# A change to a kernel

A Trainium2 kernel in raw Bass. Each change is traced through the code before it is run; then its result is given, and at the end why.

## The inputs

The reference program's inputs, by name, type and shape:

~~~text
x: float32 [64, 64, 256]
ctx_512: float32 [64, 64, 64]
L0_xattn_q_norm_w: float32 [256]
L0_xattn_k_norm_w: float32 [64]
L0_xattn_w_out: float32 [256, 256]
L0_ffn_input_ids: int32 [4, 128]
L0_ffn_gate_w: float32 [16, 256]
L0_ffn_gate_b: float32 [16]
L0_ffn_W1: float32 [16, 176, 256]
L0_ffn_W3: float32 [16, 176, 256]
L0_ffn_W2: float32 [16, 256, 176]
L0_ffn_Ws1: float32 [176, 256]
L0_ffn_Ws3: float32 [176, 256]
L0_ffn_Ws2: float32 [256, 176]
~~~

## The kernel

This version passes the check below. Parts that the changes do not touch are left out, as marked.

~~~python
import concourse.bass as bass
from concourse import mybir
from contextlib import ExitStack
RC = {"desc": 0, "tri": 16, "ia": 144, "ib": 160, "rev": 168, "tile": 200, "pos": 232, "blk": 240, "sel": 248}
def xattn_moe_kernel(
    nc: bass.Bass,
    x: bass.AP,
    ctx: bass.AP,
    wq_norm: bass.AP,
    wk_norm: bass.AP,
    w_out: bass.AP,
    gate_w: bass.AP,
    gate_b: bass.AP,
    w13: bass.AP,
    w2: bass.AP,
    ws13: bass.AP,
    ws2: bass.AP,
    const_rope: bass.AP,
    const_attn: bass.AP,
    const_pick: bass.AP,
    const_route: bass.AP,
    out: bass.AP,
):
    f32, bf16, i32 = mybir.dt.float32, mybir.dt.bfloat16, mybir.dt.int32
    ALU = mybir.AluOpType
    ACT = mybir.ActivationFunctionType
    AX = mybir.AxisListType
    P = 128
    TOK, D = x.shape
    TILES = TOK // P
    S = 64
    G, NH, NL, HD = 4, 2, 2, 16
    KV = G * HD
    E = gate_b.shape[-1]
    CAP = 128
    I2 = w13.shape[-1]
    I = I2 // 2
    IA, IB = 112, I - 112
    LN_EPS = 1e-5
    RMS_EPS = 1e-5
    FAR = 8192.0
    BLOCKS = TOK // 512
    LATE = 3
    WRING = 4
    with ExitStack() as ctx_all:
        def keep(stack, name, shape, dt):
            return stack.enter_context(nc.sbuf_tensor(name, shape, dt))
        def sem(name):
            return ctx_all.enter_context(nc.semaphore(name))
        z_rows = nc.dram_tensor("z_rows", [TOK, D], f32).ap()
        X = keep(ctx_all, "X", [P, TILES, D], f32)
        ZT = keep(ctx_all, "ZT", [P, 2, TOK], f32)
        ident = keep(ctx_all, "ident", [P, P], f32)
        GW = keep(ctx_all, "GW", [P, 2, 32], f32)
# ... lines 55 to 58 left out
        C = keep(at, "C", [P, TILES, KV], f32)
# ... lines 60 to 68 left out
        WO = keep(at, "WO", [P, NL, D], f32)
# ... lines 70 to 78 left out
        XH = keep(at, "XH", [P, 2, 2, D], f32)
        KH = keep(at, "KH", [P, 2, 2, P], f32)
        rp = keep(at, "rp", [P, 2, 3 * P], f32)
        QKT = keep(at, "QKT", [P, 2, 3, P], f32)
        KBD = keep(at, "KBD", [P, 2, 2, G * S], f32)
        QA = keep(at, "QA", [P, 2, NH, 2, P], bf16)
        KA = keep(at, "KA", [P, 2, 2, G * S], bf16)
        MX = keep(at, "MX", [P, 2, 16], bf16)
        MM = keep(at, "MM", [80, 2, P], bf16)
        PT = keep(at, "PT", [P, 2, NH, 2, 2, P], f32)
        VBD = keep(at, "VBD", [P, 2, 2, 2, 2, HD], f32)
        logsum = keep(at, "logsum", [P, 2 * P], f32)
        rsum = keep(at, "rsum", [P, 2 * P], f32)
        OT = keep(at, "OT", [P, 2, NL, 2, S], f32)
        Z = keep(at, "Z", [P, 2, D], f32)
        at.close()
        ff = ctx_all.enter_context(ExitStack())
        GA = keep(ff, "GA", [P, 2, 512], f32)
        UA = keep(ff, "UA", [P, 2, 512], f32)
        H = keep(ff, "H", [P, 2, 2, 512], f32)
        DS = keep(ff, "DS", [P, 2, 2, 512], f32)
        OUTB = keep(ff, "OUTB", [P, 2, 2, 512], f32)
        LS = keep(ff, "LS", [P, 2, 512], f32)
        GB = keep(ff, "GB", [P, E], f32)
        RW = [keep(ff, f"RW{i}", [P, TILES * E], f32) for i in range(7)]
        RS = [keep(ff, f"RS{i}", [P, TILES], f32) for i in range(4)]
        MB = keep(ff, "MB", [P, TILES * E], bf16)
# ... lines 106 to 110 left out
        HT = TILES // 4
        HN = HT * 2
        NV = 5
        OA = keep(ff, "OA", [P, 2, HN, 16, 8], bf16)
        OBE = keep(ff, "OBE", [P, HN, 8, 8], bf16)
        OBV = keep(ff, "OBV", [P, 2, HN, NV, 64], bf16)
# ... lines 117 to 129 left out
        XG = keep(ff, "XG", [P, WRING, D], f32)
        XE = keep(ff, "XE", [P, 2, 2, P], f32)
        SE = keep(ff, "SE", [P, 2, 2, P], f32)
        HE = keep(ff, "HE", [P, 2, 2, P], f32)
        YE = keep(ff, "YE", [P, WRING, D], f32)
        PS = ctx_all.enter_context(nc.psum_tensor("PS", [P, 8, 512], f32))
        B = [PS[:, i, :] for i in range(8)]
        plain_ps, swap_ps, max_ps, sc_ps, pv_ps, mix_ps = B[0], B[1], (B[2], B[3]), (B[4], B[5]), B[6], B[7]
        mixb = mix_ps[:, 256:320].bitcast(bf16)
        x_in = [sem(f"x_in{i}") for i in range(4)]
        rope_in, attc_in, wout_in, ws_in, rc_in = (sem(n) for n in ("rope_in", "attc_in", "wout_in", "ws_in", "rc_in"))
        v_in = [sem(f"v_in{i}") for i in range(2)]
        zero_done, setup_pool = sem("zero_done"), sem("setup_pool")
        const_b, tables = sem("const_b"), sem("tables")
        stats_done, aggr_done, var_done = sem("stats_done"), sem("aggr_done"), sem("var_done")
        veps_done = sem("veps_done")
        rstd_done, xhat_done, khat_done = sem("rstd_done"), sem("xhat_done"), sem("khat_done")
        shift_done, swap_done = sem("shift_done"), sem("swap_done")
        qk_transposed, roped, qkt_done = sem("qk_transposed"), sem("roped"), sem("qkt_done")
        kbd_done = [sem(f"kbd_done{b}") for b in range(2)]
        ka_done, qa_done, max_scored, max_done = sem("ka_done"), sem("qa_done"), sem("max_scored"), sem("max_done")
        max_transposed, mm_done, scored, probs_done = sem("max_transposed"), sem("mm_done"), sem("scored"), sem("probs_done")
        pv_done, log_done, rsum_done, ot_done = sem("pv_done"), sem("log_done"), sem("rsum_done"), sem("ot_done")
        projected, x1_done, z_stats, z_aggr, z_var = sem("projected"), sem("x1_done"), sem("z_stats"), sem("z_aggr"), sem("z_var")
        z_done, z_transposed, zt_done = sem("z_done"), sem("z_transposed"), sem("zt_done")
        z_stored = [sem(f"z_stored{i}") for i in range(2)]
        def after(eng, s, n):
            if not isinstance(n, int) or n > 0:
                eng.wait_ge(s, n)
        FIRST, LOOP0, LOOP1, LAST = -2, 8, 30, TILES + 7
        X_CHUNKS = [(0, 1), (1, 4), (4, 8), (8, TILES)]
        def pipeline(eng, body):
            for t in range(FIRST, LOOP0):
                body(t, t % 2, t // 2)
            with eng.Fori(0, (LOOP1 - LOOP0) // 2) as i:
                for p in range(2):
                    body(i * 2 + (LOOP0 + p), p, i + LOOP0 // 2)
            for t in range(LOOP1, LAST):
                body(t, t % 2, t // 2)
        def active(t, lag):
            return not isinstance(t, int) or 0 <= t - lag < TILES
        def x_loaded(eng, t, lag):
            if isinstance(t, int):
                for c, (lo, _) in enumerate(X_CHUNKS):
                    if t - lag == lo:
                        eng.wait_ge(x_in[c], 32)
        def key_blocks(eng, u, q, b):
            eng.wait_ge(qkt_done, u + 1)
            after(eng, scored, u - 1)
            after(eng, ka_done, u - 1)
            eng.tensor_tensor(KBD[:, q, b, :].rearrange("p (g k) -> p g k", g=G),
                              QKT[:, q, NL, b * S:(b + 1) * S].unsqueeze(1).to_broadcast([P, G, S]),
                              kmask[:, :].unsqueeze(2).to_broadcast([P, G, S]), ALU.mult).then_inc(kbd_done[b], 1)
        xe_ps, ge_ps, ye_bank = (B[6], B[7]), (B[5], B[0]), (B[1], B[2])
        block = ctx_all.enter_context(nc.Block())
        lg_done, ls_done, lt_done, l_done = sem("lg_done"), sem("ls_done"), sem("lt_done"), sem("l_done")
        rt = sem("rt")
        exp_done, ln_done, sqrt_done = sem("exp_done"), sem("ln_done"), sem("sqrt_done")
        mask_done, prefix_done, cnt_done = sem("mask_done"), sem("prefix_done"), sem("cnt_done")
        hot_done, dispatched, lay_done, listed, lists_done = (
            sem("hot_done"), sem("dispatched"), sem("lay_done"), sem("listed"), sem("lists_done"))
        gu_done, silu_done, h_done, dn_done, dn_copied, res_done, late_res_done = (
            sem("gu_done"), sem("silu_done"), sem("h_done"), sem("dn_done"), sem("dn_copied"), sem("res_done"),
            sem("late_res_done"))
        res_stored = [sem(f"res_stored{i}") for i in range(2)]
        w_in = [sem(f"w_in{i}") for i in range(WRING)]
        xg_in = [sem(f"xg_in{i}") for i in range(WRING)]
        xe_t, xe_done, ge_done, se_done, he_done, ye_ps, ye_done = (
            sem("xe_t"), sem("xe_done"), sem("ge_done"), sem("se_done"), sem("he_done"), sem("ye_ps"), sem("ye_done"))
        added = sem("added")
        ctx_v = ctx.rearrange("(n k) (gp g2 d) -> n k gp g2 d", k=S, gp=2, g2=2)
        @block.sync
        def _(sp):
            x_v = x.rearrange("(n p) c -> p n c", p=P)
            c_v = ctx.rearrange("(n p) c -> p n c", p=P)
            def load_x(c):
                lo, hi = X_CHUNKS[c]
                sp.dma_start(C[:, lo:hi, :], c_v[:, lo:hi, :]).then_inc(x_in[c], 16)
                sp.dma_start(X[:, lo:hi, :], x_v[:, lo:hi, :]).then_inc(x_in[c], 16)
            load_x(0)
            sp.dma_start(ident[:, :], const_rope[:, 0:P]).then_inc(rope_in, 16)
            sp.dma_start(ropec[:, :, :], const_rope[:, P:3 * P].rearrange("p (a b) -> p a b", a=2)).then_inc(rope_in, 16)
            sp.dma_start(kmask[:, :], const_rope[:, 3 * P:3 * P + G]).then_inc(rope_in, 16)
            sp.dma_start(wqn[:, :, :], wq_norm).then_inc(rope_in, 16)
            sp.dma_start(wkn[:, :], wk_norm).then_inc(rope_in, 16)
            load_x(1)
            sp.dma_start(attc[:, :], const_attn).then_inc(attc_in, 16)
            sp.dma_start(pickf[:, :], const_pick).then_inc(attc_in, 16)
            load_x(2)
            sp.dma_start(WO[:, :, :], w_out).then_inc(wout_in, 16)
            load_x(3)
            sp.dma_start(rc[:, :], const_route).then_inc(rc_in, 16)
            sp.dma_start(WS13[:, :, :], ws13).then_inc(ws_in, 16)
            sp.dma_start(WS2[0:IA, 0, :], ws2[0:IA, :]).then_inc(ws_in, 16)
            sp.dma_start(WS2[0:IB, 1, :], ws2[IA:I, :]).then_inc(ws_in, 16)
            sp.dma_start(GW[:, :, 0:E], gate_w).then_inc(ws_in, 16)
            def body(t, p, i2):
                if active(t, 2):
                    u, q = t - 2, p
                    if isinstance(t, int) and t == 2:
                        sp.wait_ge(zero_done, 1)
                    after(sp, pv_done, u - 1)
                    for g2 in range(2):
                        for b in range(2):
                            sp.dma_start(VBD[g2 * S:(g2 + 1) * S, q, b, :, g2, :],
                                         ctx_v[u * 2 + b, :, :, g2, :]).then_inc(v_in[q], 16)
                if active(t, 6):
                    u, q = t - 6, p
                    sp.wait_ge(z_done, u + 1)
                    sp.dma_start(z_rows[bass.ds(u * P, P), :] if not isinstance(u, int) else z_rows[u * P:(u + 1) * P, :],
                                 Z[:, q, :]).then_inc(z_stored[q], 16)
            pipeline(sp, body)
            sp.wait_ge(zt_done, TILES)
            sp.wait_ge(z_stored[0], 16 * (TILES // 2))
            sp.wait_ge(z_stored[1], 16 * (TILES // 2))
            sp.dma_start(GB[:, :], gate_b.to_broadcast([P, E])).then_inc(rc_in, 16)
            def load_w(e, r):
                sp.dma_start(W13[:, r, :, :], w13[e, :, :, :]).then_inc(w_in[r], 16)
                sp.dma_start(W2[0:IA, r, 0, :], w2[e, 0:IA, :]).then_inc(w_in[r], 16)
                sp.dma_start(W2[0:IB, r, 1, :], w2[e, IA:I, :]).then_inc(w_in[r], 16)
            for e in range(WRING):
                load_w(e, e)
            out_v = out.rearrange("(n j p) c -> n p j c", j=2, p=P)
            def store_res(n, k):
                sp.dma_start(out_v[n * 2 + k, :, :, :], OUTB[:, 0, k, :].rearrange("p (j c) -> p j c", j=2)).then_inc(res_stored[k], 16)
            with sp.Fori(0, BLOCKS - LATE) as n:
                for k in range(2):
                    sp.wait_ge(res_done, n * 2 + (k + 1))
                    store_res(n, k)
            for n in range(LATE):
                for k in range(2):
                    sp.wait_ge(late_res_done, n * 2 + (k + 1))
                    store_res(BLOCKS - LATE + n, k)
            with sp.Fori(0, E // WRING - 1) as n:
                for r in range(WRING):
                    sp.wait_ge(ye_ps, n * WRING + (r + 1))
                    load_w(n * WRING + (WRING + r), r)
        @block.gpsimd
        def _(pool):
            pool.memset(VBD[:, :, :, :, :, :], 0.0).then_inc(zero_done, 1)
            pool.memset(GW[:, :, E:2 * E], 0.0).then_inc(zero_done, 1)
            pool.memset(neghalf[:, :], -0.5).then_inc(setup_pool, 1)
            pool.memset(zero[:, :], 0.0).then_inc(setup_pool, 1)
            pool.wait_ge(setup_pool, 2)
            def body(t, p, i2):
                if active(t, 1):
                    key_blocks(pool, t - 1, (p + 1) % 2, 1)
                if active(t, -1):
                    u, q = t + 1, (p + 1) % 2
                    pool.wait_ge(xhat_done, u + 1)
                    after(pool, qk_transposed, u - 1)
                    xs = XH[:, q, 0, :].rearrange("p (n h d) -> p n h d", h=2, d=8)
                    hs = XH[:, q, 1, :].rearrange("p (n h d) -> p n h d", h=2, d=8)
                    for h in range(2):
                        pool.tensor_tensor(hs[:, :, 1 - h, :], xs[:, :, h, :], zero[:, :].unsqueeze(1).to_broadcast([P, 16, 8]), ALU.add).then_inc(swap_done, 1)
                lo = 0 if active(t, -2) else 2
                hi = 3 if active(t, 6) else 2
                if lo < hi:
                    q = (p + 1) % 2
                    if lo == 0:
                        pool.wait_ge(var_done, (t + 3) * 3)
                    if hi == 3:
                        pool.wait_ge(z_var, (t - 5) * 2)
                    after(pool, z_done, t - 7)
                    pool.tensor_tensor(rstd[:, q, lo:hi], var_in[:, q, lo:hi], neghalf[:, lo:hi], ALU.pow).then_inc(rstd_done, 1)
                    pool.wait_ge(rstd_done, t + 3)
                    pool.tensor_tensor(shift[:, q, lo:hi], negmean[:, q, lo:hi], rstd[:, q, lo:hi], ALU.mult).then_inc(shift_done, 1)
                if active(t, 0):
                    u, q = t, p
                    pool.wait_ge(roped, (u + 1) * 2)
                    after(pool, scored, u - 1)
                    after(pool, qa_done, (u - 1) * 2)
                    after(pool, kbd_done[0], u - 1)
                    pool.tensor_tensor(QKT[:, q, :, :].rearrange("p a b -> p (a b)"), rp[:, 0, :], rp[:, 1, :], ALU.add).then_inc(qkt_done, 1)
            pipeline(pool, body)
            def block_h(m, q):
                pool.wait_ge(silu_done, m * 4 + 4)
                after(pool, dn_done, m - 1)
                pool.tensor_tensor(H[0:IA, q, 0, :], GA[0:IA, 0, :], UA[0:IA, 0, :], ALU.mult).then_inc(h_done, 1)
                pool.tensor_tensor(H[0:IB, q, 1, :], GA[0:IB, 1, :], UA[0:IB, 1, :], ALU.mult).then_inc(h_done, 1)
            def block_res(m, first):
                for k in range(2):
                    pool.wait_ge(dn_copied, m * 2 + (k + 1))
                    if not first:
                        pool.wait_ge(res_stored[k], m * 16)
                    pool.tensor_tensor(OUTB[:, 0, k, :].rearrange("p (j c) -> p j c", j=2),
                                       DS[:, 0, k, :].rearrange("p (j c) -> p j c", j=2),
                                       X[:, bass.ds(m * 4 + 2 * k, 2), :] if not isinstance(m, int) else X[:, m * 4 + 2 * k:m * 4 + 2 * k + 2, :],
                                       ALU.add).then_inc(res_done, 1)
            pool.wait_ge(zt_done, TILES)
            for k in range(2):
                pool.wait_ge(z_stored[k], 16 * (TILES // 2))
            block_h(0, 0)
            block_h(1, 1)
            block_res(0, True)
            with pool.Fori(0, BLOCKS // 2 - 2) as n:
                for k in range(2):
                    block_h(n * 2 + (2 + k), k)
                    block_res(n * 2 + (1 + k), False)
            def gather(e):
                if e >= WRING:
                    pool.wait_ge(xe_t, e - WRING + 1)
                pool.indirect_dma_start(out=XG[:, e % WRING, :], out_offset=None, in_=z_rows,
                                        in_offset=bass.IndirectOffsetOnAxis(ap=idx[:, e:e + 1], axis=0)).then_inc(xg_in[e % WRING], 16)
            pool.wait_ge(lists_done, 2)
            pool.wait_ge(z_stored[0], 16 * (TILES // 2))
            pool.wait_ge(z_stored[1], 16 * (TILES // 2))
            for e in range(WRING):
                gather(e)
            block_h(BLOCKS - 2, 0)
            block_h(BLOCKS - 1, 1)
            gather(WRING)
            for k in range(2):
                pool.wait_ge(res_stored[k], 16 * BLOCKS)
            for e in range(E):
                if e and WRING + e < E:
                    gather(WRING + e)
                pool.wait_ge(ye_done, e + 1)
                if e:
                    pool.wait_ge(added, 16 * e)
                pool.indirect_dma_start(out=out, out_offset=bass.IndirectOffsetOnAxis(ap=idx[:, e:e + 1], axis=0),
                                        in_=YE[:, e % WRING, :], in_offset=None, compute_op=ALU.add).then_inc(added, 16)
            pool.wait_ge(added, 16 * E)
        @block.scalar
        def _(act):
            nc.scalar.preload_act_table_set("natural_log_exp_and_others")
            def constants():
                act.wait_ge(rope_in, 80)
                act.activation(identb[:, :], ident[:, :], ACT.Copy).then_inc(const_b, 1)
                act.wait_ge(attc_in, 32)
                act.activation(pick[:, :, :].rearrange("p a b -> p (a b)"), pickf[:, :], ACT.Copy).then_inc(const_b, 1)
                for q in range(2):
                    for b in range(2):
                        act.activation(KA[S:P, q, b, :], attc[S:P, 0:256], ACT.Copy).then_inc(const_b, 1)
                        for nh in range(NH):
                            act.activation(QA[S:P, q, nh, b, :], attc[S:P, 256:384], ACT.Copy).then_inc(const_b, 1)
                    act.activation(MM[0:S, q, :], attc[0:S, 384:512], ACT.Copy).then_inc(const_b, 1)
            def body(t, p, i2):
                if active(t, -1):
                    u, q = t + 1, (p + 1) % 2
                    act.wait_ge(shift_done, t + 2)
                    after(act, qk_transposed, u - 1)
                    after(act, swap_done, (u - 1) * 2)
                    act.activation(XH[:, q, 0, :], X[:, u, :], ACT.Identity, bias=shift[:, p, 0:1], scale=rstd[:, p, 0:1]).then_inc(xhat_done, 1)
                if isinstance(t, int) and t == 0:
                    constants()
                if active(t, 2):
                    u, q = t - 2, p
                    act.wait_ge(max_transposed, u + 1)
                    after(act, scored, u - 1)
                    act.activation(MM[S:S + 16, q, :], mixb[0:16, :], ACT.Copy, scale=-1.0).then_inc(mm_done, 1)
                if active(t, 7):
                    u = t - 7
                    act.wait_ge(z_transposed, u + 1)
                    zt = ZT[:, :, bass.ds(u * P, P)] if not isinstance(u, int) else ZT[:, :, u * P:(u + 1) * P]
                    act.activation(zt, mix_ps[:, 0:2 * P].rearrange("p (a b) -> p a b", a=2), ACT.Copy).then_inc(zt_done, 1)
                if active(t, 1):
# ... lines 387 to 391 left out
                if active(t, 6):
                    u, q = t - 6, p
                    act.wait_ge(shift_done, t + 3)
                    after(act, z_transposed, u - 1)
                    if not isinstance(u, int):
                        act.wait_ge(z_stored[q], (i2 - 3) * 16)
                    elif u >= 2:
                        act.wait_ge(z_stored[q], 16 * (u // 2))
                    act.activation(Z[:, q, :], X[:, u, :], ACT.Identity, bias=shift[:, 1 - q, 2:3], scale=rstd[:, 1 - q, 2:3]).then_inc(z_done, 1)
# ... lines 401 to 428 left out
            def block_silu(m, bank=0):
                act.wait_ge(gu_done, m * 3 + 3)
                after(act, h_done, m * 2)
                act.activation(GA[0:IA, 0, :], B[bank][0:IA, :], ACT.Silu).then_inc(silu_done, 1)
                act.activation(UA[0:IA, 0, :], B[bank + 1][0:IA, :], ACT.Copy).then_inc(silu_done, 1)
                act.activation(GA[0:IB, 1, :], B[bank + 2][0:IB, :], ACT.Silu).then_inc(silu_done, 1)
                act.activation(UA[0:IB, 1, :], B[bank + 2][IB:2 * IB, :], ACT.Copy).then_inc(silu_done, 1)
            def block_dn(m):
                act.wait_ge(dn_done, m + 1)
                after(act, res_done, m * 2)
                for k in range(2):
                    act.activation(DS[:, 0, k, :], B[3 + k][:, :], ACT.Copy).then_inc(dn_copied, 1)
# ... lines 441 to 444 left out
            block_dn(0)
            with act.Fori(0, BLOCKS // 2 - 2) as n:
                for k in range(2):
                    block_silu(n * 2 + (2 + k))
                    block_dn(n * 2 + (1 + k))
            block_silu(BLOCKS - 2)
            block_silu(BLOCKS - 1)
            with act.Fori(0, E // WRING) as n:
                for r in range(WRING):
# ... lines 454 to 458 left out
        def _(pe):
            pe.wait_ge(rope_in, 80)
            def body(t, p, i2):
# ... lines 462 to 471 left out
                def score(nh):
                    u, q = t - 2, p
                    rows = slice(nh * S, (nh + 1) * S)
                    for b in range(2):
                        for gp in range(2):
                            col = (b * 2 + gp) * P
                            pe.matmul(sc_ps[nh][:, col:col + P], KBD[rows, q, b, gp * P:(gp + 1) * P],
                                      QKT[rows, q, 0:NL, b * S:(b + 1) * S], start=(b == 0 and gp == 0), stop=False,
                                      skip_group_check=True)
                if active(t, 2):
                    after(pe, probs_done, t - 2)
                    score(0)
                if (active(t, 7) or active(t, 2)) and active(t, 5):
                    after(pe, x1_done, t - 4)
                if active(t, 7):
# ... lines 487 to 505 left out
                if active(t, 1):
                    u, q = t - 1, (p + 1) % 2
                    if isinstance(t, int) and u == 0:
                        pe.wait_ge(const_b, 16)
                    pe.wait_ge(ka_done, u + 1)
# ... lines 511 to 517 left out
                if active(t, 3):
                    u, q = t - 3, (p + 1) % 2
                    pe.wait_ge(probs_done, u + 1)
                    if isinstance(u, int):
                        pe.wait_ge(v_in[q], 64 * (u // 2 + 1))
                    else:
                        pe.wait_ge(v_in[q], (i2 * 2 - 3 + p - q) * 32 + 64)
                    after(pe, ot_done, u)
# ... lines 526 to 535 left out
                if active(t, 4):
                    u, q = t - 4, p
                    if isinstance(t, int) and u == 0:
                        pe.wait_ge(wout_in, 16)
                    pe.wait_ge(ot_done, u + 1)
# ... lines 541 to 561 left out
            for k in range(2):
# ... lines 563 to 565 left out
                last.then_inc(lt_done, 1)
            def block_gu(m, q, first=0):
                after(pe, silu_done, (m - (m == 1)) * 4)
                cols = slice(m * 512, (m + 1) * 512) if isinstance(m, int) else bass.ds(m * 512, 512)
                for bank, lo, hi in ((0, 0, IA), (1, IA, 2 * IA), (2, 2 * IA, I2)):
                    for c in range(2):
                        last = pe.matmul(B[first + bank][0:hi - lo, :], WS13[:, c, lo:hi], ZT[:, c, cols], start=(c == 0), stop=(c == 1))
                    last.then_inc(gu_done, 1)
            def block_down(m, q):
                pe.wait_ge(h_done, m * 2 + 2)
                if m > BLOCKS - LATE:
                    pe.wait_ge(late_res_done, (m - (BLOCKS - LATE)) * 2)
                else:
                    after(pe, dn_copied, m * 2)
                for j in range(4):
                    o = B[3 + j // 2][:, (j % 2) * D:(j % 2 + 1) * D]
                    pe.matmul(o, H[0:IA, q, 0, j * P:(j + 1) * P], WS2[0:IA, 0, :], start=True, stop=False)
                    last = pe.matmul(o, H[0:IB, q, 1, j * P:(j + 1) * P], WS2[0:IB, 1, :], start=False, stop=True)
                last.then_inc(dn_done, 1)
            def prefix():
                pe.wait_ge(mask_done, 3)
                pe.wait_ge(silu_done, 8)
                pe.matmul(B[5][:, :], trib[:, :], MB[:, :], start=True, stop=False, skip_group_check=True)
                for i in range(TILES - 1):
                    later = B[5][:, (i + 1) * E:TILES * E].rearrange("p (n e) -> p n e", e=E)
                    rep = MB[:, i * E:(i + 1) * E].unsqueeze(1).to_broadcast([P, TILES - 1 - i, E])
                    pe.matmul(later, onesb[:, :], rep, start=False, stop=(i == TILES - 2), skip_group_check=True)
                pe.matmul(B[6][:, :], onesb[:, :], MB[:, :], start=True, stop=True).then_inc(prefix_done, 1)
            def dispatch(c):
                pe.wait_ge(hot_done, c + 1)
                for i in range(HT):
                    for h, bank in ((0, B[7]), (1, B[5])):
                        last = pe.matmul(bank[:, 0:NV * 64], OA[:, c % 2, i * 2 + h, :, :].rearrange("p a e -> p (a e)"),
                                         OBV[:, c % 2, i * 2 + h, :, :].rearrange("p v b -> p (v b)"),
                                         start=(c == 0 and i == 0), stop=(c == 3 and i == HT - 1), skip_group_check=True)
                last.then_inc(dispatched, 1)
            def lists():
                pe.wait_ge(lay_done, 1)
                for hv in range(4):
                    h, v = hv // 2, hv % 2
                    last = pe.matmul(B[6][:, v * E + h * 8:v * E + h * 8 + 8], lay[:, hv, :, :].rearrange("p b a -> p (b a)"),
                                     rc[:, RC["blk"]:RC["blk"] + 8], start=True, stop=True)
                last.then_inc(listed, 1)
            block_gu(0, 0)
            block_gu(1, 1, first=5)
            pe.wait_ge(l_done, 2)
            block_down(0, 0)
# ... lines 613 to 620 left out
            dispatch(1)
            block_gu(5, 1)
            dispatch(2)
            dispatch(3)
            block_down(4, 0)
            lists()
            block_gu(6, 0)
            block_down(5, 1)
            block_gu(7, 1)
            def expert_t(n, r):
                q = r % 2
                pe.wait_ge(xg_in[r], n * 16 + 16)
                e = n * WRING + r
                after(pe, xe_done, e - 1)
                for c in range(2):
                    last = pe.transpose(xe_ps[q][:, c * P:(c + 1) * P], XG[:, r, c * P:(c + 1) * P], ident[:, :])
                last.then_inc(xe_t, 1)
            def expert_gu(n, r):
                q = r % 2
                e = n * WRING + r
                pe.wait_ge(w_in[r], n * 48 + 48)
                pe.wait_ge(xe_done, e + 1)
                after(pe, he_done, (e - 1) * 2)
                for k, (lo, hi) in enumerate(((0, IA), (IA, 2 * IA), (2 * IA, I2))):
                    for c in range(2):
                        last = pe.matmul(ge_ps[q][0:hi - lo, k * P:(k + 1) * P], W13[:, r, c, lo:hi], XE[:, q, c, :],
                                         start=(c == 0), stop=(c == 1))
                last.then_inc(ge_done, 1)
            def expert_down(n, r):
                q = r % 2
                e = n * WRING + r
                pe.wait_ge(he_done, e * 2 + 2)
                after(pe, ye_done, e - 1)
                pe.matmul(ye_bank[q][:, 0:D], HE[0:IA, q, 0, :], W2[0:IA, r, 0, :], start=True, stop=False)
                pe.matmul(ye_bank[q][:, 0:D], HE[0:IB, q, 1, :], W2[0:IB, r, 1, :], start=False, stop=True).then_inc(ye_ps, 1)
            def experts(n):
                for r in range(WRING):
                    if r < WRING - 1:
                        expert_t(n, r + 1)
                    else:
                        expert_t(n + 1, 0) if not (isinstance(n, int) and n == E // WRING - 1) else None
                    if not (isinstance(n, int) and n == 0 and r == 0):
                        expert_gu(n, r)
                    if r > 0:
                        expert_down(n, r - 1)
                    elif not (isinstance(n, int) and n == 0):
                        expert_down(n - 1, WRING - 1)
            expert_t(0, 0)
            block_down(BLOCKS - 2, 0)
            expert_gu(0, 0)
            block_down(BLOCKS - 1, 1)
            experts(0)
            with pe.Fori(1, E // WRING - 1) as n:
                experts(n)
            experts(E // WRING - 1)
            expert_down(E // WRING - 1, WRING - 1)
        @block.vector
        def _(dve):
            dve.wait_ge(rope_in, 80)
            for v in range(2):
                for nl in range(NL):
                    dve.tensor_scalar(ropet[:, v, nl, :], ropec[:, v, :], wqn[:, v, nl:nl + 1], HD ** -0.5, ALU.mult, ALU.mult).then_inc(tables, 1)
                dve.tensor_scalar(ropet[:, v, NL, :], ropec[:, v, :], wkn[:, v:v + 1], None, ALU.mult).then_inc(tables, 1)
            dve.memset(negmean[:, :, :], 0.0).then_inc(tables, 1)
            dve.wait_ge(tables, 7)
            def body(t, p, i2):
                rolled = not isinstance(t, int)
                q = (p + 1) % 2
                def stats_ready():
                    if active(t, -2):
                        dve.wait_ge(stats_done, (t + 3) * 2)
                    if active(t, 6):
                        dve.wait_ge(z_stats, t - 5)
                if active(t, -2):
                    x_loaded(dve, t, -2)
                    dve.bn_stats(stats[:, q, 0, :], X[:, t + 2, :]).then_inc(stats_done, 1)
                    dve.bn_stats(stats[:, q, 1, :], C[:, t + 2, :]).then_inc(stats_done, 1)
                if active(t, 5):
                    u = t - 5
                    dve.wait_ge(projected, u + 1)
                    dve.tensor_tensor(X[:, u, :], X[:, u, :], mix_ps[:, 0:D], ALU.add).then_inc(x1_done, 1)
                if rolled:
                    stats_ready()
                if active(t, 1):
                    key_blocks(dve, t - 1, q, 0)
                if not rolled:
                    stats_ready()
                if active(t, -2):
# ... lines 709 to 736 left out
                if active(t, 5):
                    if not rolled:
                        dve.wait_ge(x1_done, t - 4)
                    dve.bn_stats(stats[:, q, 2, :], X[:, t - 5, :]).then_inc(z_stats, 1)
# ... lines 741 to 762 left out
            N = TILES * E
            step = [0]
            def link(ins):
                step[0] += 1
                ins.then_inc(rt, 1)
                dve.wait_ge(rt, step[0])
            def rcc(name, n):
                return rc[:, RC[name]:RC[name] + n]
            def te(ap):
                return ap.rearrange("p (n e) -> p n e", e=E)
            def per_tile(ap):
                return ap.unsqueeze(2).to_broadcast([P, TILES, E])
            def per_expert(ap):
                return ap.unsqueeze(1).to_broadcast([P, TILES, E])
# ... lines 777 to 781 left out
            L = RW[0]
# ... lines 783 to 811 left out
            M = RW[3]
# ... lines 813 to 836 left out
            link(dve.tensor_tensor(te(low[:, :]), te(no[:, :]), per_expert(cnt[:, :]), ALU.mult))
            link(dve.tensor_tensor(place[:, :], B[5][:, :], off[:, :], ALU.add))
            link(dve.tensor_tensor(low[:, :], place[:, :], low[:, :], ALU.is_lt))
            link(dve.scalar_tensor_tensor(out=place[:, :], in0=low[:, :], scalar=FAR, in1=place[:, :], op0=ALU.mult, op1=ALU.add))
            link(dve.tensor_copy(slot_i[:, :], place[:, :]))
            link(dve.tensor_scalar(ab_i[:, 0, :], slot_i[:, :], 3, None, ALU.logical_shift_right))
            link(dve.tensor_scalar(ab_i[:, 1, :], slot_i[:, :], 7, None, ALU.bitwise_and))
            link(dve.tensor_copy(hib[:, :], ab_i[:, 0, :]))
            link(dve.tensor_copy(lob[:, :], ab_i[:, 1, :]))
            def quarter(t, c, n):
                return t[:, c * HN * 8:(c + 1) * HN * 8].rearrange("p (n e) -> p n e", e=8).unsqueeze(2).to_broadcast([P, HN, n, 8])
            for c in range(4):
                if c >= 2:
                    dve.wait_ge(dispatched, c - 1)
                dve.tensor_tensor(OA[:, c % 2, :, :, :], iat[:, :, :].unsqueeze(1).to_broadcast([P, HN, 16, 8]),
                                  quarter(hib, c, 16), ALU.is_equal)
                link(dve.tensor_tensor(OBE[:, :, :, :], ibt[:, :, :].unsqueeze(1).to_broadcast([P, HN, 8, 8]),
                                       quarter(lob, c, 8), ALU.is_equal))
                for v in range(4):
                    dve.tensor_tensor(OBV[:, c % 2, :, v, :].rearrange("p n (b e) -> p n b e", e=8), OBE[:, :, :, :],
                                      quarter(wv[v], c, 8), ALU.mult)
                dve.tensor_scalar(OBV[:, c % 2, :, 4, :], OBE[:, :, :, :].rearrange("p n b e -> p n (b e)"),
                                  rcc("pos", 1), None, ALU.mult).then_inc(hot_done, 1)
                dve.wait_ge(hot_done, c + 1)
            dve.wait_ge(dispatched, 4)
            for h, bank in ((0, B[7]), (1, B[5])):
                ins = dve.tensor_tensor(dg[:, h, :, :], bank[:, 0:NV * 64].rearrange("p (v e) -> p v e", e=8),
                                        rcc("blk", 8).unsqueeze(1).to_broadcast([P, NV * 8, 8]), ALU.mult)
            link(ins)
            link(dve.tensor_reduce(dv[:, :, :, :].rearrange("p h v b -> p (h v b)"), dg[:, :, :, :].rearrange("p h v e -> p (h v) e"), AX.X, ALU.add))
            drv = dr[:, :, :].rearrange("p (h v) b -> p h v b", v=2)
            dve.scalar_tensor_tensor(out=drv[:, :, 0, :], in0=dv[:, :, 3, :], scalar=float(P), in1=dv[:, :, 4, :], op0=ALU.mult, op1=ALU.add)
            link(dve.tensor_tensor(drv[:, :, 1, :], dv[:, :, 1, :], dv[:, :, 2, :], ALU.add))
            link(dve.tensor_tensor(drv[:, :, 1, :], drv[:, :, 1, :], dv[:, :, 0, :], ALU.add))
            dve.tensor_tensor(lay[:, :, :, :].rearrange("p v b a -> p (v b) a"),
                              dr[:, :, :].rearrange("p v b -> p (v b)").unsqueeze(2).to_broadcast([P, 32, 16]),
                              rcc("sel", 16).unsqueeze(1).to_broadcast([P, 32, 16]), ALU.mult).then_inc(lay_done, 1)
            dve.wait_ge(listed, 1)
            dve.tensor_copy(idx[:, :], B[6][:, 0:E]).then_inc(lists_done, 1)
            dve.tensor_copy(wslot[:, :], B[6][:, E:2 * E]).then_inc(lists_done, 1)
            dve.wait_ge(lists_done, 2)
            def late_res(m):
                dve.wait_ge(dn_done, m + 1)
                for k in range(2):
                    dve.wait_ge(res_stored[k], m * 16)
                    dve.tensor_tensor(OUTB[:, 0, k, :].rearrange("p (j c) -> p j c", j=2),
                                      B[3 + k][:, :].rearrange("p (j c) -> p j c", j=2),
                                      X[:, m * 4 + 2 * k:m * 4 + 2 * k + 2, :], ALU.add).then_inc(late_res_done, 1)
            def xe(e, r):
                q = r % 2
                dve.wait_ge(xe_t, e + 1)
                after(dve, ge_done, e - 1)
                dve.tensor_copy(XE[:, q, :, :].rearrange("p a b -> p (a b)"), xe_ps[q][:, 0:2 * P]).then_inc(xe_done, 1)
            def he(e, r):
                q = r % 2
                dve.wait_ge(se_done, e * 2 + 2)
                after(dve, ye_ps, e - 1)
                dve.tensor_tensor(HE[0:IA, q, 0, :], ge_ps[q][0:IA, P:2 * P], SE[0:IA, q, 0, :], ALU.mult).then_inc(he_done, 1)
                dve.tensor_tensor(HE[0:IB, q, 1, :], ge_ps[q][IB:2 * IB, 2 * P:3 * P], SE[0:IB, q, 1, :], ALU.mult).then_inc(he_done, 1)
            def ye(e, r):
                q = r % 2
                dve.wait_ge(ye_ps, e + 1)
                after(dve, added, (e - WRING + 1) * 16)
                dve.tensor_scalar(YE[:, r, :], ye_bank[q][:, 0:D], wslot[:, bass.ds(e, 1)] if not isinstance(e, int) else wslot[:, e:e + 1], None, ALU.mult).then_inc(ye_done, 1)
            def experts(n, first=False, last=False):
                for r in range(WRING):
                    e = n * WRING + r
                    if not (last and r == WRING - 1):
                        xe(e + 1, (r + 1) % WRING)
                    he(e, r)
                    if not (first and r == 0):
                        ye(e - 1, (r - 1) % WRING)
            late_res(BLOCKS - 3)
            xe(0, 0)
            late_res(BLOCKS - 2)
            late_res(BLOCKS - 1)
            experts(0, first=True)
            with dve.Fori(1, E // WRING - 1) as n:
                experts(n)
            experts(E // WRING - 1, last=True)
            ye(E - 1, WRING - 1)
_INS = ["x", "ctx", "wq_norm", "wk_norm", "w_out", "gate_w", "gate_b", "w13", "w2", "ws13", "ws2",
        "const_rope", "const_attn", "const_pick", "const_route"]
def _constants(np):
    p = np.arange(128)
    pos = np.arange(64)
    inv = (np.float32(1.0) / np.float32(10000.0) ** (np.arange(0, 16, 2, dtype=np.float32) / np.float32(16))).astype(np.float32)
    ang = np.outer(inv[p % 8], np.tile(pos, 2).astype(np.float32)).astype(np.float32)
    sign = np.where(p % 16 < 8, -1.0, 1.0)[:, None]
    kmask = (p[:, None] % 64 // 16 == np.arange(4)[None, :])
    rope = np.concatenate([np.eye(128), np.cos(ang), np.sin(ang) * sign, kmask], 1)
    attn = np.zeros((128, 544))
    j = np.arange(64)[:, None]
    attn[64:, 0:256] = np.tile(np.where(pos[None, :] > j, -1e30, 0.0), (1, 4))
    attn[64:, 256:384] = np.tile(np.eye(64), (1, 2))
    attn[:64, 384:512] = np.tile(np.where(j > pos[None, :], -1e30, 0.0), (1, 2))
    attn[:, 512:544] = p[:, None] // 64 == np.arange(32)[None, :] // 16
    pick = np.zeros((80, 8, 2, 64))
    pick[:64] = np.eye(64)[:, None, None, :]
    for blk in range(8):
        nb, gp = blk // 2, blk % 2
        for g2 in range(2):
            pick[64 + nb * 4 + gp * 2 + g2, blk, g2, :] = 1.0
    route = np.zeros((128, 264))
    tok = np.arange(32)[None, :] * 128 + p[:, None]
    route[:, RC["desc"]:RC["desc"] + 16] = 16 - np.arange(16)
    route[:, RC["tri"]:RC["tri"] + 128] = p[:, None] < p[None, :]
    route[:, RC["ia"]:RC["ia"] + 16] = np.arange(16)
    route[:, RC["ib"]:RC["ib"] + 8] = np.arange(8)
    route[:, RC["rev"]:RC["rev"] + 32] = 127 - tok
    route[:, RC["tile"]:RC["tile"] + 32] = np.arange(32)
    route[:, RC["pos"]] = p
    route[:, RC["blk"]:RC["blk"] + 8] = p[:, None] % 8 == np.arange(8)[None, :]
    route[:, RC["sel"]:RC["sel"] + 16] = p[:, None] // 8 == np.arange(16)[None, :]
    return {"const_rope": rope, "const_attn": attn, "const_pick": pick.reshape(80, 1024), "const_route": route}
def kernel(**inputs):
    import numpy as np
# ... lines 954 to 960 left out
    def rows(w):
        return w[order].reshape(2, 128, -1).transpose(1, 0, 2)
    def gate_up(w1, w3):
        return rows(np.concatenate([w1[:112], w3[:112], w1[112:], w3[112:]], 0).T)
    wq, wk = a["L0_xattn_q_norm_w"], a["L0_xattn_k_norm_w"]
    arrays = {
# ... lines 967 to 969 left out
        "wk_norm": np.stack([np.tile(wk[kv], 2), np.tile(wk[kvswap], 2)], 1),
# ... lines 971 to 981 left out
    for name in _INS:
        v = np.ascontiguousarray(arrays[name])
        feed[name] = v
        args.append(nc.dram_tensor(name, v.shape, mybir.dt.from_np(v.dtype), kind="ExternalInput").ap())
    args.append(nc.dram_tensor("out", (4096, 256), mybir.dt.float32, kind="ExternalOutput").ap())
# ... lines 987 to 991 left out
~~~

## The check

Each version is built for the chip and then run in the instruction-level simulator with its race detector on. The run must end, and the outputs must be finite and agree with the reference within bounds. A version can fail by a data race, a semaphore race, a deadlock, NaN or inf, wrong values, a read of memory that it has not written, or a refusal by the build. The simulator fills memory that was never written with NaN and refuses most reads of bytes that still belong to an earlier tile.

## Change 1, to the kernel above

~~~diff
--- before.py
+++ after.py
@@ -251,7 +251,8 @@
                 load_w(e, e)
             out_v = out.rearrange("(n j p) c -> n p j c", j=2, p=P)
             def store_res(n, k):
-                sp.dma_start(out_v[n * 2 + k, :, :, :], OUTB[:, 0, k, :].rearrange("p (j c) -> p j c", j=2)).then_inc(res_stored[k], 16)
+                slot = n % 2 if isinstance(n, int) else 0
+                sp.dma_start(out_v[n * 2 + k, :, :, :], OUTB[:, slot, k, :].rearrange("p (j c) -> p j c", j=2)).then_inc(res_stored[k], 16)
             with sp.Fori(0, BLOCKS - LATE) as n:
                 for k in range(2):
                     sp.wait_ge(res_done, n * 2 + (k + 1))
@@ -659,8 +660,10 @@
                         expert_t(n, r + 1)
                     else:
                         expert_t(n + 1, 0) if not (isinstance(n, int) and n == E // WRING - 1) else None
-                    if not (isinstance(n, int) and n == 0 and r == 0):
-                        expert_gu(n, r)
+                    if isinstance(n, int) and n == 0 and r < 2:
+                        expert_gu(0, 1) if r else expert_down(0, 0)
+                        continue
+                    expert_gu(n, r)
                     if r > 0:
                         expert_down(n, r - 1)
                     elif not (isinstance(n, int) and n == 0):
@@ -878,8 +881,8 @@
             def late_res(m):
                 dve.wait_ge(dn_done, m + 1)
                 for k in range(2):
-                    dve.wait_ge(res_stored[k], m * 16)
-                    dve.tensor_tensor(OUTB[:, 0, k, :].rearrange("p (j c) -> p j c", j=2),
+                    dve.wait_ge(res_stored[k], (m - 1 if m > BLOCKS - LATE + 1 else BLOCKS - LATE) * 16)
+                    dve.tensor_tensor(OUTB[:, m % 2, k, :].rearrange("p (j c) -> p j c", j=2),
                                       B[3 + k][:, :].rearrange("p (j c) -> p j c", j=2),
                                       X[:, m * 4 + 2 * k:m * 4 + 2 * k + 2, :], ALU.add).then_inc(late_res_done, 1)
             def xe(e, r):
@@ -903,12 +906,16 @@
                     e = n * WRING + r
                     if not (last and r == WRING - 1):
                         xe(e + 1, (r + 1) % WRING)
-                    he(e, r)
-                    if not (first and r == 0):
+                    if first and r == 0:
+                        ye(0, 0)
+                    else:
+                        he(e, r)
+                    if not (first and r < 2):
                         ye(e - 1, (r - 1) % WRING)
             late_res(BLOCKS - 3)
             xe(0, 0)
             late_res(BLOCKS - 2)
+            he(0, 0)
             late_res(BLOCKS - 1)
             experts(0, first=True)
             with dve.Fori(1, E // WRING - 1) as n:
~~~

### Trace

1. The diff, in order.
   - `store_res`: the source becomes `OUTB[:, slot, k, :]`, with `slot = n % 2` for an int n and 0 for a loop register. It still increments `res_stored[k]`.
   - PE `experts`: for n=0, r=0 runs `expert_down(0, 0)` and r=1 runs `expert_gu(0, 1)`, each followed by `continue`. This touches banks B[1] and B[0] and semaphores `ye_ps` and `ge_done`.
   - DVE `late_res`: the wait on `res_stored[k]` changes, and the destination becomes `OUTB[:, m % 2, k, :]`.
   - DVE `experts`: for first, r=0 does `ye(0, 0)` instead of `he(0, 0)`, and `ye` is skipped for r < 2.
   - DVE tail: `he(0, 0)` moves between `late_res(BLOCKS - 2)` and `late_res(BLOCKS - 1)`.

2. Constants and slots. TOK is 4096, so TILES=32 and BLOCKS=8, with LATE=3. `B[5][:, :]` takes 512 = TILES*E columns, so E=16. `OUTB` is declared `[P, 2, 2, 512]`, so index 1 exists and no space is added. Pool `block_res` handles m=0 and then m=1..4, all in slot 0. SP's `Fori(0, 5)` stores those from slot 0. The late stores have int n = 5, 6, 7, giving slots 1, 0, 1. `late_res(5)`, `late_res(6)` and `late_res(7)` write slots 1, 0, 1. Writer and reader agree for every block.

3. PE order at the end: t(0), down block 6, gu(0), down block 7, t(1), down(0), t(2), gu(1), t(3), gu(2), down(1), and so on. Is any expert lost or repeated? r=0 emits down(0), r=1 emits gu(1) alone, and r=2 emits gu(2) and down(1). Each expert appears once.
   DVE order: late 5, xe(0), late 6, he(0), late 7, xe(1), ye(0), xe(2), he(1), xe(3), he(2), ye(1). Each appears once, and the semaphore counts stay in expert order.

4. Can the new order hang? `block_down(6)` needs `late_res_done` of 2, from late 5. `xe(0, 0)` needs `xe_t` 1, from the transpose before `block_down(6)`. Late 6 needs `dn_done` 7, which `block_down(6)` gives. `expert_gu(0, 0)` needs `xe_done` 1, which precedes late 6. `he(0, 0)` needs `se_done` 2, which follows `ge_done` 1; gu(0) stands before `block_down(7)` on PE. The ScalarE expert body is left out, but its program order puts it after `block_silu(BLOCKS - 1)`. `block_down(7)` needs `late_res_done` of 4, from late 6, which DVE issues before `he(0, 0)`. Late 7 then gets `dn_done` 8. `expert_down(0, 0)` gets `he_done` 2, and `ye(0, 0)` gets `ye_ps` 1. No cycle appears in the printed waits.

5. Banks. Down(0) writes B[1]. Its last earlier user is block 7's gate/up, read by `block_silu(7)`. Pool waits `silu_done` 32 before block 7's `h_done`, and `block_down(7)` waits `h_done` 16 before down(0). B[0], written by gu(1), is covered by the same chain. The transpose t(2) overwrites B[6] after `xe_done` 1. gu(2) overwrites B[5] after `he_done` 2, which is he(0). Down(2) on B[1] waits `ye_done` 1. For the SBUF operand `HE[:, 0]`, he(2) waits `ye_ps` 1, from down(0). These close.

6. Weight ring: `sp.wait_ge(ye_ps, n * WRING + (r + 1))` reloads ring slot 0 after down(0). gu(0), the other reader of that ring slot, precedes down(0) on PE and feeds it through `he_done`. The earlier down(0) is safe.

7. The waits on `res_stored[k]`. The new threshold is `(m - 1 if m > BLOCKS - LATE + 1 else BLOCKS - LATE) * 16`.
   - m=5: 80, so stores 0..4 have landed. Can a later store add to the count? Store 5 needs `late_res_done`, which late 5 gives only after this wait. The 80 is exact.
   - m=6: 80, already met in DVE's own order for each k. It writes slot 0, last read by store 4, which is complete. Store 5 reads slot 1, so the bytes are disjoint.
   - m=7: 96, meant to say that store 5 has finished reading slot 1.

8. Which increments can meet 96? After 80, store 5 adds 16 to `res_stored[k]` and store 6 adds another 16 to the same semaphore. SP issues store 6 after `sp.wait_ge(late_res_done, n * 2 + (k + 1))`, with values 3 and 4 for n=1. Late 6 provides those values, and it waited only for 80 and `dn_done` 7. Does any wait demand store 5's completion before store 6 is issued? SP waits only on `late_res_done`. `block_down(6)` waits `late_res_done` 2, which shows that the DVE writes of block 5 are done, not that the store is. Pool's wait for `16 * BLOCKS` comes only at the end. So stores 5 and 6 may both be in flight on one semaphore.

9. Does the shared SP queue order them? The Trainium skill's DMA page says completion is not FIFO per issuing engine. It also says that a semaphore rises by ones from up to 16 engines, and that two DMAs in flight sharing a semaphore can satisfy a threshold before the first has landed. Here 80 + 10 from store 5 + 6 from store 6 makes 96 while six engines of store 5 still read `OUTB[:, 1, k, :]`. Late 7 then overwrites that slot. The removed wait of 96 for m=6 was what kept store 6 from being issued before store 5 had completed.

10. Could the time between late 6 and late 7 close it? `he(0, 0)` and the wait for `dn_done` 8 add delay, but neither depends on store 5. That is timing and not an order. The final wait for 128 is a full total and is unaffected. SP's `store_res(7)` waits for `late_res_done` 5 and 6, and its source values are right.

11. Weighing. The reordered expert work closes, and values on an ordinary schedule would be right. The one open place is the wait for 96 in `late_res(7)`, which increments of stores 5 and 6 can jointly meet. The overwrite of slot 1 is its consequence and relies on the same ambiguous count, so the semaphore fault should be reported first. The race detector is expected to stop on `res_stored[k]`.

Verdict before the run: it fails with a semaphore race (chance of passing: 9 in 100).

### Result

The version failed with a semaphore race.

~~~text
SemaphoreRace: DVE (I-3567) waits for semaphore $174 res_stored0 >= 96, which can be met by SP (I-271) (incremented it to 96) and also by SP (I-275) (incremented it to 112): on hardware the wait may pass after either.
~~~

## Trying a fix

Steps 8 and 9 found it: I-3567 is the wait of `late_res(7)`, I-271 store 5 and I-275 store 6, both at k=0; k=1 has the same slip. Store 6 must follow store 5's completion; waiting on SP leaves `late_res(6)` free to run early.

~~~diff
--- before.py
+++ after.py
@@ -261,4 +261,6 @@
                 for k in range(2):
                     sp.wait_ge(late_res_done, n * 2 + (k + 1))
+                    if n == 1:
+                        sp.wait_ge(res_stored[k], (BLOCKS - LATE + 1) * 16)
                     store_res(BLOCKS - LATE + n, k)
             with sp.Fori(0, E // WRING - 1) as n:
~~~

Store 6 is now issued only after `res_stored[k]` reaches 96, so its increments come after those that `late_res(7)` counts. Store 7 still follows that wait through `late_res_done`, and Pool's 128 is the full total. The new wait needs only store 5, already issued, so no cycle arises. No memory or semaphore is added. The remaining risk is a fault in the reordered expert work, whose ScalarE part is left out; the printed waits close there. Chance of passing: 90 in 100.

The patched version passed the check.

The run confirms that holding store 6 on SP until store 5 completes removes the race on both `res_stored` semaphores, with the reordered expert work intact; it was not run on a chip. The patch cures the fault. It gives up the overlap of stores 5 and 6 within each k and holds back SP's later issues, `load_w` included. A separate semaphore for block 5's store at each k would keep that overlap, if `late_res(7)` and Pool both waited on it and Pool's total on `res_stored[k]` were lowered by 16; this was not run.

## Why change 1 failed

The deciding rule comes from the Trainium skill's DMA page: two DMAs in flight on one semaphore can fill a threshold before the earlier has landed. A chip could be harmed, because the DVE may overwrite slot 1 while block 5's store still reads it (not run).

Before the change, `late_res` waited for `m * 16`, so block 5's store had finished before block 6's write and thus before its store.

The trace in hindsight. The forecast before the first run was right, and by the real cause. Step 8 decided it, and step 9 added the rule and a consistent example. The thresholds 80, 80 and 96 and the slots 1, 0, 1 recount correctly.

Step 4 rested partly on the left-out ScalarE expert body. The patched version passes with the reordered expert work of steps 3 to 6 unchanged, so the check found no second fault there. The early overwrite of slot 1 named in steps 9 and 11 is prevented, because the 96 of `late_res(7)` can now come only from stores up to store 5.

To carry over. When a second buffer slot lets a wait be lowered, check whether that wait also kept two DMAs on one semaphore from being in flight together. If it did, a threshold above the count before both and below the count after both no longer identifies which DMA finished, unless it is the earlier DMA's full count and the later DMA is issued only after a wait for the earlier one's completion.
